# A change to a kernel

A Trainium2 kernel in Tile for eight cores. Each change is traced through the code before it is run; then its result is given, and at the end why.

## The inputs

From the reference program:

~~~python
kernel_name = 'mk_hybrid_d1_jaxref_r8_36182b'
~~~

The reference program's inputs, by name, type and shape, before any split over the cores:

~~~text
L0_attn_a_x: bfloat16 [2, 2048, 128]
L0_attn_a_Wq: bfloat16 [128, 128]
L0_attn_a_bq: bfloat16 [128]
L0_attn_a_Wk: bfloat16 [128, 128]
L0_attn_a_bk: bfloat16 [128]
L0_attn_a_Wv: bfloat16 [128, 128]
L0_attn_a_bv: bfloat16 [128]
L0_attn_a_Wo: bfloat16 [128, 128]
L0_attn_a_bo: bfloat16 [128]
L0_attn_b_W_up: bfloat16 [128, 128]
L0_attn_b_W_v: bfloat16 [128, 128]
L0_attn_b_W_proj: bfloat16 [128, 128]
L0_attn_b_identity: bfloat16 [128]
L0_attn_b_W_scan_raw: bfloat16 [128, 128]
L0_ffn_Wg: bfloat16 [128, 16]
L0_ffn_w1: bfloat16 [16, 128, 512]
L0_ffn_w2: bfloat16 [16, 512, 128]
~~~

## The kernel

This version passes the check below. Parts that the changes do not touch are left out, as marked.

~~~python
import numpy as np
import concourse.bass as bass
import concourse.tile as tile
from concourse import mybir
F32 = mybir.dt.float32
F16 = mybir.dt.float16
BF16 = mybir.dt.bfloat16
ALU = mybir.AluOpType
ACTF = mybir.ActivationFunctionType
AX = mybir.AxisListType
P = 128
CAP = 96
NE = 16
NS = NE * CAP
GROUP = [list(range(8))]
PAD = 64
BIG = 2040.0
def input_shard_spec():
    return {"L0_attn_a_x": ("core_a", None, None)}
def _polar_coeffs(l, n):
    out, u = [], 1.0
    for _ in range(n):
        if l / u >= 1 - 5e-6:
            c = ((15 / 8) / u, (-10 / 8) / u**3, (3 / 8) / u**5)
        else:
            q, r = (3 * l + u) / 4, (l + 3 * u) / 4
            for _ in range(100):
                A = np.array([[l, l**3, l**5, 1], [q, q**3, q**5, -1], [r, r**3, r**5, 1], [u, u**3, u**5, -1]])
# ... lines 29 to 32 left out
        out.append(tuple(float(v) for v in c))
        l = c[0] * l + c[1] * l**3 + c[2] * l**5
        u = 2 - l
    return out
def kernel(tc, ins, outs):
    K(tc, ins, outs).run()
class K:
    def __init__(self, tc, ins, outs):
        self.tc, self.nc, self.out = tc, tc.nc, outs[0]
        self.i = {k.replace("L0_", ""): v for k, v in ins.items()}
    def const(self, arr, name, dt, eng=None):
        nc = self.nc
        t = self.cp.tile(list(arr.shape), dt, name=name)
        np_dt = {F32: np.float32, F16: np.float16, BF16: mybir.dt.np(BF16) if hasattr(mybir.dt, "np") else None}[dt]
        if dt == BF16:
            import ml_dtypes
            np_dt = ml_dtypes.bfloat16
        d = nc.inline_tensor(np.ascontiguousarray(arr.astype(np_dt)), name="c_" + name)
        (eng or nc.sync).dma_start(out=t[:], in_=d[:])
        return t
    def core_const(self, arr, name, dt, idx):
        import ml_dtypes
        nc = self.nc
        t = self.cp.tile(list(arr.shape[1:]), dt, name=name)
        np_dt = {F32: np.float32, F16: np.float16, BF16: ml_dtypes.bfloat16}[dt]
        a2 = np.ascontiguousarray(arr.astype(np_dt).reshape(arr.shape[0], P, -1))
        d = nc.inline_tensor(a2, name="c_" + name)
        o = t[:]
        if len(t.shape) > 2:
            o = o.rearrange({3: "p a b -> p (a b)", 4: "p a b c -> p (a b c)"}[len(t.shape)])
        nc.sync.dma_start(out=o.unsqueeze(1) if False else o, in_=d[bass.ds(idx, 1), :, :].rearrange("o p f -> p (o f)"))
        return t
    def run(self):
        tc, nc = self.tc, self.nc
        pid = nc.partition_id()
        self.pid = pid
        self.j = pid % 4
        with tc.sbuf_pool(name="const", bufs=1) as self.cp, tc.sbuf_pool(name="persist", bufs=1) as self.pp:
            self.setup()
            self.attention()
            self.ffn(self.x1, "f1", self.x2)
            self.scan()
            self.ffn(self.x3, "f2", self.x4)
            self.store()
    def setup(self):
        nc, tc, i = self.nc, self.tc, self.i
        cp, pp = self.cp, self.pp
        nc.scalar.preload_act_table_set("natural_log_exp_and_others")
        xb = i["attn_a_x"]
        self.epsc = pp.tile([P, 1], F32, name="epsc")
        nc.vector.memset(self.epsc[:], 1e-5)
        self.xo = pp.tile([P, 4, P], BF16, name="xo")
        self.xall = pp.tile([P, 16, P], BF16, name="xall")
        self.wnat = pp.tile([P, 8, P], BF16, name="wnat")
        self.bqk = pp.tile([P, 2], BF16, name="bqk")
        self.bvo = pp.tile([P, 2, P], BF16, name="bvo")
        names = ["attn_a_Wq", "attn_a_Wk", "attn_a_Wv", "attn_a_Wo", "attn_b_W_up", "attn_b_W_v", "attn_b_W_proj", "attn_b_W_scan_raw"]
        eye = np.eye(P)
        xv = xb.rearrange("b (p g j) c -> p g j (b c)", g=4, j=4)
        xr = xb.rearrange("b (k p) c -> p k (b c)", p=P)
        nc.scalar.dma_start(out=self.xall[:, 0:4, :], in_=xr[:, 0:4, :])
        nc.sync.dma_start(out=self.xo[:].unsqueeze(2), in_=xv[:, :, bass.ds(self.j, 1), :])
        self.idb = self.const(eye, "idb", BF16)
        nc.scalar.dma_start(out=self.wnat[:, 0, :], in_=i[names[0]][:, :])
        nc.scalar.dma_start(out=self.wnat[:, 1, :], in_=i[names[1]][:, :])
        self.idh = self.const(eye, "idh", F16)
        nc.sync.dma_start(out=self.bqk[:, 0:1], in_=i["attn_a_bq"][:].rearrange("(p o) -> p o", o=1))
        nc.sync.dma_start(out=self.bqk[:, 1:2], in_=i["attn_a_bk"][:].rearrange("(p o) -> p o", o=1))
        hm = np.zeros((P, 4)); hm[np.arange(P), (np.arange(P) % 32) // 8] = 1
        self.hmask = self.const(hm, "hmask", F32)
        nc.scalar.dma_start(out=self.wnat[:, 2, :], in_=i[names[2]][:, :])
        kk, gg, ppn = np.arange(P)[:, None, None], np.arange(4)[None, :, None], np.arange(8)[None, None, :]
        m = np.stack([(16 * ppn + 4 * gg + jj >= kk).astype(np.float32) for jj in range(4)])
        self.mask = self.core_const(m, "mask", BF16, self.j)
        nc.sync.dma_start(out=self.bvo[:, 0, :], in_=i["attn_a_bv"][:].partition_broadcast(P))
        for q in range(1, 4):
            nc.sync.dma_start(out=self.xall[:, 4 * q:4 * q + 4, :], in_=xr[:, 4 * q:4 * q + 4, :])
        nc.sync.dma_start(out=self.wnat[:, 7, :], in_=i[names[7]][:, :])
        self.idf = self.const(eye, "idf", F32)
        E = np.zeros((P, P))
        for c in range(4):
            E[32 * c + 8, 32 * c:32 * c + 32] = 1
        self.Esum = self.const(E, "Esum", F32)
        hs = np.zeros((P, 16)); hs[np.arange(P), np.arange(P) // 8] = 1
        self.hsum = self.const(hs, "hsum", F32)
        for n in range(3, 7):
            nc.sync.dma_start(out=self.wnat[:, n, :], in_=i[names[n]][:, :])
        nc.sync.dma_start(out=self.bvo[:, 1, :], in_=i["attn_a_bo"][:].partition_broadcast(P))
        self.x1 = pp.tile([P, 4, P], F32, name="x1")
        self.x2 = pp.tile([P, 4, P], F32, name="x2")
        self.x3 = pp.tile([P, 4, P], F32, name="x3")
        self.x4 = pp.tile([P, 4, P], BF16, name="x4")
    def setup_late(self):
        nc, tc, i = self.nc, self.tc, self.i
        cp, pp = self.cp, self.pp
        self.w1 = pp.tile([P, NE, 512], BF16, name="w1")
        self.w2 = pp.tile([P, NE, 4, P], BF16, name="w2")
        for q in range(4):
            nc.gpsimd.dma_start(out=self.w1[:, 4 * q:4 * q + 4, :], in_=i["ffn_w1"][4 * q:4 * q + 4].rearrange("e c f -> c e f"))
            nc.gpsimd.dma_start(out=self.w2[:, 4 * q:4 * q + 4], in_=i["ffn_w2"][4 * q:4 * q + 4].rearrange("e (k f) d -> f e k d", f=P))
        wgb = pp.tile([P, NE], BF16, name="wgb")
        nc.sync.dma_start(out=wgb[:], in_=i["ffn_Wg"][:, :])
        self.wg = pp.tile([P, NE], F32, name="wg")
        nc.vector.tensor_copy(out=self.wg[:], in_=wgb[:])
        self.iota_s = self.const(np.broadcast_to(np.arange(NS), (P, NS)), "iota_s", F16, nc.gpsimd)
        self.iota_e = self.const(np.broadcast_to(np.arange(NE), (P, 4, NE)), "iota_e", F32)
        self.iota_k = self.const(np.arange(P)[:, None] + CAP * np.arange(NE)[None, :], "iota_k", F32)
        L = np.triu(np.ones((P, P)), 1)
        self.Lh = self.const(L, "Lh", F16)
        wA = np.zeros((8, 8, P, P)); wB = np.zeros((8, P, 8, 2))
        for c in range(8):
            for r in range(8):
# ... lines 145 to 147 left out
                wB[c, :, r, 1] = (b2 == b and j2 < j)
        eye = np.eye(P)
        self.rA = self.core_const(wA.transpose(0, 2, 1, 3), "rA", F16, self.pid)
        self.rB = self.core_const(wB, "rB", F16, self.pid)
        g = np.arange(P) // 32; d = np.arange(P) % 32
        bo = np.zeros((P, 4)); bo[np.arange(P), g] = 1
        self.bones = self.const(bo, "bones", F16)
        sl = np.zeros((64, 16, P))
        for lm in range(16):
            for gg_ in range(4):
                sl[4 * lm + gg_, lm, 32 * gg_:32 * gg_ + 32] = 1.0 / (lm // 4 + 1)
        self.slm = self.const(sl, "slm", F16)
        sel = np.zeros((P, 4, P))
        for l in range(4):
            sel[32 * l + d, l, np.arange(P)] = 1
        self.sel = self.const(sel, "sel", F16)
        self.bmask = self.const((g[:, None, None] == np.arange(4)[None, :, None]) * np.ones((1, 1, 32)), "bmask", F16)
        def shift(s):
            G, H = np.zeros((P, P)), np.zeros((P, P))
            for gg_ in range(4):
                for dd in range(32):
                    src = gg_ - s
                    if src >= 0:
                        G[32 * src + dd, 32 * gg_ + dd] = 1
                    else:
                        H[32 * (src + 4) + dd, 32 * gg_ + dd] = 1
            return G, H
        self.sh = self.const(np.stack(shift(1) + shift(2), 1), "sh", F16)
        G, H = shift(1)
        sc = np.zeros((4, P, 6, P))
        for jj in range(4):
            for k in range(1, 4):
                sc[jj, :, 2 * k - 2] = eye if jj >= k else G
                sc[jj, :, 2 * k - 1] = 0 if jj >= k else H
        self.shc = self.core_const(sc, "shc", F16, self.j)
        fx = np.ones((4, P, 1)); fx[:2, :32] = 0
        self.fix = self.core_const(fx, "fix", F32, self.j)
        idn = pp.tile([P, 4], BF16, name="idn")
        for gg_ in range(4):
            nc.gpsimd.dma_start(out=idn[32 * gg_:32 * gg_ + 32, :], in_=i["attn_b_identity"][:].rearrange("(l d) -> d l", d=32))
        self.ident = pp.tile([P, 4], F16, name="ident")
        nc.vector.tensor_copy(out=self.ident[:], in_=idn[:])
    def ln(self, pool, x, n, tag, outs):
        nc = self.nc
        st = pool.tile([P, n, 6], F32, name="st_" + tag)
        mv = pool.tile([P, n, 2], F32, name="mv_" + tag)
        rs = pool.tile([P, n], F32, name="rs_" + tag)
        for k in range(n):
            nc.vector.bn_stats(out=st[:, k, :], in_=x[:, k, :])
        for k in range(n):
            nc.vector.bn_aggr(out=mv[:, k, :], in_=st[:, k, :])
        nc.scalar.activation(rs[:], mv[:, :, 1], ACTF.Ln, bias=self.epsc[:])
        nc.scalar.activation(rs[:], rs[:], ACTF.Exp, scale=-0.5)
        for k in range(n):
            for o in outs:
                nc.vector.tensor_scalar(o[:, k, :], x[:, k, :], mv[:, k, 0:1], rs[:, k:k + 1], ALU.subtract, ALU.mult)
    def attention(self):
        nc, tc = self.nc, self.tc
        with tc.sbuf_pool(name="att", bufs=1) as ap, tc.sbuf_pool(name="attp", bufs=4) as ppool:
            self._attention(ap, ppool)
    def _attention(self, ap, ppool):
        nc, tc, pp = self.nc, self.tc, self.pp
        xno = ap.tile([P, 4, P], F16, name="xno")
        xn = ap.tile([P, 16, P], F16, name="xn")
        wT = pp.tile([P, 8, P], BF16, name="wT")
        xnT = ap.tile([P, 16, P], F16, name="xnT")
        xnoT = ap.tile([P, 4, P], F16, name="xnoT")
        kT = ap.tile([P, 2048], F16, name="kT")
        qT = ap.tile([P, 512], F16, name="qT")
        qx = ap.tile([P, 4, 512], F16, name="qx")
        va = ap.tile([P, 16, 16, 10], BF16, name="va")
        wo4 = ap.tile([P, 4, 4, 32], BF16, name="wo4")
        woT = ap.tile([P, 4, P], BF16, name="woT")
        att = ap.tile([P, 4, 512], F16, name="att")
        bqs = ap.tile([P, 2], F32, name="bqs")
        xb = ap.tile([P, 4, P], F32, name="xbo")
        self.wT = wT
        nc.gpsimd.memset(va[:, :, :, 8:9], 1.0)
        nc.gpsimd.memset(wo4[:], 0.0)
        nc.vector.tensor_copy(out=bqs[:], in_=self.bqk[:])
        with tc.psum_pool(name="psx", bufs=1) as pS, tc.psum_pool(name="psm", bufs=2) as pM, \
                tc.manual_schedule(engines={mybir.EngineType.PE}):
            po = [pS.tile([P, 512], F32, name="po%d" % b) for b in range(2)]
            for b in range(2):
                nc.vector.memset(po[b][:], 0.0)
            psv = [pS.tile([P, 2, 512], F32, name="S%d" % b) for b in range(2)]
            def wtrans(n, eng):
                ps = pM.tile([P, 512], BF16, name="ptw", tag="m")
                nc.tensor.transpose(ps[:, 0:P], self.wnat[:, n, :], self.idb[:])
                eng(out=wT[:, n, :], in_=ps[:, 0:P])
            act_copy = lambda out, in_: nc.scalar.copy(out, in_)
            wtrans(0, act_copy)
            wtrans(1, act_copy)
            self.ln(ap, self.xo, 4, "xo", [xno])
            ps = pM.tile([P, 512], F16, name="pto", tag="m")
            for g in range(4):
                nc.tensor.transpose(ps[:, g * P:(g + 1) * P], xno[:, g, :], self.idh[:])
            nc.scalar.copy(xnoT[:].rearrange("p g t -> p (g t)"), ps[:])
            pq = pM.tile([P, 512], F32, name="pq", tag="m")
            nc.tensor.matmul(pq[:], wT[:, 0, :], xnoT[:].rearrange("p g t -> p (g t)"), start=True, stop=True)
            nc.vector.tensor_scalar(qT[:], pq[:], bqs[:, 0:1], float(8 ** -0.5), ALU.add, ALU.mult)
            for s in range(4):
                nc.vector.tensor_scalar(qx[:, s, :], qT[:], self.hmask[:, s:s + 1], None, ALU.mult)
            wtrans(2, act_copy)
            def chunk_ln(q):
                self.ln(ap, self.xall[:, 4 * q:4 * q + 4, :], 4, "xa%d" % q, [xn[:, 4 * q:4 * q + 4, :]])
            def chunk_pe(q):
                ps = pM.tile([P, 512], F16, name="pta", tag="m")
                for k in range(4):
                    nc.tensor.transpose(ps[:, k * P:(k + 1) * P], xn[:, 4 * q + k, :], self.idh[:])
                if q == 0:
                    nc.scalar.copy(xnT[:, 4 * q:4 * q + 4, :].rearrange("p g t -> p (g t)"), ps[:])
                else:
                    nc.vector.tensor_copy(out=xnT[:, 4 * q:4 * q + 4, :].rearrange("p g t -> p (g t)"), in_=ps[:])
            def chunk_kv(q):
                pk = pM.tile([P, 512], F32, name="pk", tag="m")
                nc.tensor.matmul(pk[:], wT[:, 1, :], xnT[:, 4 * q:4 * q + 4, :].rearrange("p g t -> p (g t)"), start=True, stop=True)
                nc.vector.tensor_scalar(kT[:, 512 * q:512 * q + 512], pk[:], bqs[:, 1:2], None, ALU.add)
                pv = pM.tile([P, 4, P], F32, name="pv", tag="m")
                for k in range(4):
                    nc.tensor.matmul(pv[:, k, :], xnT[:, 4 * q + k, :], wT[:, 2, :], start=True, stop=True)
                nc.vector.tensor_tensor(va[:, 4 * q:4 * q + 4, :, 0:8], pv[:].rearrange("p k (h d) -> p k h d", d=8),
                                        self.bvo[:, 0, :].rearrange("p (h d) -> p h d", d=8).unsqueeze(1).to_broadcast([P, 4, 16, 8]), ALU.add)
            chunk_ln(0)
            chunk_pe(0)
            chunk_kv(0)
            chunk_ln(1)
            self.setup_late()
            steps = []
            for u in range(4):
                sp = u % 2
                for kb in range(16):
                    for ss in ([[2 * sp], [2 * sp + 1]] if kb < 8 else [[2 * sp, 2 * sp + 1]]):
                        steps.append((u, kb, ss))
            ns = len(steps)
            pts = {}
            def emit_S(i):
                u, kb, ss = steps[i]
                pr, S, n = u // 2, psv[i % 2], P - 8 * kb
                for si, s in enumerate(ss):
                    for b in range(2):
                        rg = 2 * pr + b
                        rhs = qx[32 * rg:32 * rg + 32, s, :].rearrange("p (g t) -> p g t", g=4)[:, :, 8 * kb:]
                        nc.tensor.matmul(S[:, b, 4 * n * si:4 * n * (si + 1)].rearrange("p (g t) -> p g t", g=4),
                                         kT[32 * rg:32 * rg + 32, kb * P:(kb + 1) * P], rhs, start=True, stop=True,
                                         tile_position=(32 * rg, 0))
            def emit_exp(i):
                u, kb, ss = steps[i]
                S, n, nh = psv[i % 2], P - 8 * kb, 2 * len(ss)
                pt = ppool.tile([P, 1024], BF16, name="pt", tag="pt")
                ptv = pt[:, 0:nh * 4 * n]
                nc.scalar.activation(ptv.rearrange("p (b f) -> p b f", b=2), S[:, :, 0:4 * n * len(ss)], ACTF.Exp)
                band = ptv.rearrange("p (h g t) -> p h g t", h=nh, g=4)[:, :, :, 0:8]
                nc.vector.tensor_tensor(band, band, self.mask[:].unsqueeze(1).to_broadcast([P, nh, 4, 8]), ALU.mult)
                pts[i] = ptv
            def emit_PV(i):
                u, kb, ss = steps[i]
                pr, sp, nh = u // 2, u % 2, 2 * len(ss)
                ptv = pts.pop(i)
                for si, s in enumerate(ss):
                    for b in range(2):
                        h, c = 4 * (2 * pr + b) + s, 2 * b + (s - 2 * sp)
                        nc.tensor.matmul(po[u % 2][32 * c:32 * c + 9, :].rearrange("p (g t) -> p g t", g=4)[:, :, 8 * kb:],
                                         va[:, kb, h, 0:9], ptv.rearrange("p (h g t) -> p h g t", h=nh, g=4)[:, b * len(ss) + si],
                                         start=(kb == 0), stop=(kb == 15), tile_position=(0, 32 * c), skip_group_check=True)
            def norm(u):
                raw = ppool.tile([P, 512], F32, name="raw", tag="raw", bufs=2)
                nc.vector.tensor_copy(out=raw[:], in_=po[u % 2][:])
                yield
                pb = pM.tile([P, 512], F32, name="pb", tag="m")
                nc.tensor.matmul(pb[:], self.Esum[:], raw[:], start=True, stop=True)
                rc = ppool.tile([P, 512], F32, name="rc", tag="rc", bufs=2)
                nc.vector.reciprocal(rc[:], pb[:])
                nc.vector.tensor_tensor(att[:, u, :], raw[:], rc[:], ALU.mult)
                yield
            def side():
                for q in range(1, 4):
                    chunk_pe(q)
                    yield
                    chunk_kv(q)
                    if q < 3:
                        chunk_ln(q + 1)
                    yield
                    yield
                    yield
                yield from self.polar(ap, pM)
                for u in range(4):
                    pr, sp = u // 2, u % 2
                    for c in range(4):
                        h = 4 * (2 * pr + c // 2) + 2 * sp + c % 2
                        nc.gpsimd.tensor_copy(out=wo4[:, u, c, 0:8], in_=self.wnat[:, 3, 8 * h:8 * h + 8])
                for n in (4, 5, 6):
                    wtrans(n, nc.vector.tensor_copy)
                    yield
                ps = pM.tile([P, 512], BF16, name="ptwo", tag="m")
                for u in range(4):
                    nc.tensor.transpose(ps[:, u * P:(u + 1) * P], wo4[:, u].rearrange("p c d -> p (c d)"), self.idb[:])
                nc.vector.tensor_copy(out=woT[:].rearrange("p u d -> p (u d)"), in_=ps[:])
                nc.gpsimd.tensor_tensor(xb[:], self.xo[:], self.bvo[:, 1, :].unsqueeze(1).to_broadcast([P, 4, P]), ALU.add)
                yield
            gens = [side()]
            emit_S(0)
            emit_S(1)
            for i in range(ns):
                emit_exp(i)
                if i + 2 < ns:
                    emit_S(i + 2)
                emit_PV(i)
                for gen in list(gens):
                    if next(gen, self) is self:
                        gens.remove(gen)
                u = steps[i][0]
                if i + 1 == ns or steps[i + 1][0] != u:
                    gens.append(norm(u))
            for gen in gens:
                for _ in gen:
                    pass
            px = pM.tile([P, 4, P], F32, name="px", tag="m")
            for g in range(4):
                for u in range(4):
                    nc.tensor.matmul(px[:, g, :], att[:, u, g * P:(g + 1) * P], woT[:, u, :], start=(u == 0), stop=(u == 3))
            nc.vector.tensor_tensor(self.x1[:], xb[:], px[:], ALU.add)
    def polar(self, ap, pM):
        nc = self.nc
        X = ap.tile([P, P], F32, name="pX0")
        nc.vector.tensor_copy(out=X[:], in_=self.wnat[:, 7, :])
        ones = ap.tile([P, P], F32, name="pones")
        nc.gpsimd.memset(ones[:], 1.0)
        ps = pM.tile([P, 512], F32, name="pp", tag="m")
        nc.tensor.matmul(ps[:, 0:P], X[:], X[:], start=True, stop=True)
        sq = ap.tile([P, P], F32, name="psq")
        nrm = ap.tile([P, 1], F32, name="pnrm")
        nc.scalar.activation(sq[:], ps[:, 0:P], ACTF.Square, accum_out=nrm[:])
        yield
        ps = pM.tile([P, 512], F32, name="pp", tag="m")
        nc.tensor.matmul(ps[:, 0:1], ones[:], nrm[:], start=True, stop=True)
        sc = ap.tile([P, 1], F32, name="psc")
        nc.scalar.activation(sc[:], ps[:, 0:1], ACTF.Ln)
        nc.scalar.activation(sc[:], sc[:], ACTF.Exp, scale=-0.25)
        Xs = ap.tile([P, P], F32, name="pXs")
        nc.vector.tensor_scalar(Xs[:], X[:], sc[:], None, ALU.mult)
        yield
        ps = pM.tile([P, 512], F32, name="pp", tag="m")
        nc.tensor.transpose(ps[:, 0:P], Xs[:], self.idf[:])
        XT = ap.tile([P, P], F32, name="pXT0")
        nc.vector.tensor_copy(out=XT[:], in_=ps[:, 0:P])
        yield
        X = Xs
        for it, (a, b, c) in enumerate(_polar_coeffs(1e-5, 10)):
            ps = pM.tile([P, 512], F32, name="pp", tag="m")
            nc.tensor.matmul(ps[:, 0:P], X[:], X[:], start=True, stop=True)
            A = ap.tile([P, P], F32, name="pA", tag="pA", bufs=2)
            nc.vector.tensor_copy(out=A[:], in_=ps[:, 0:P])
            aI = ap.tile([P, P], F32, name="paI", tag="paI", bufs=2)
            nc.gpsimd.tensor_scalar(aI[:], self.idf[:], a, None, ALU.mult)
            bA = ap.tile([P, P], F32, name="pbA", tag="pbA", bufs=2)
            nc.vector.scalar_tensor_tensor(bA[:], A[:], b, aI[:], ALU.mult, ALU.add)
            yield
            ps = pM.tile([P, 512], F32, name="pp", tag="m")
            nc.tensor.matmul(ps[:, 0:P], A[:], A[:], start=True, stop=True)
            B = ap.tile([P, P], F32, name="pB", tag="pB", bufs=2)
            nc.vector.scalar_tensor_tensor(B[:], ps[:, 0:P], c, bA[:], ALU.mult, ALU.add)
            yield
            ps = pM.tile([P, 512], F32, name="pp", tag="m")
            nc.tensor.matmul(ps[:, 0:P], XT[:], B[:], start=True, stop=True)
            nc.tensor.matmul(ps[:, P:2 * P], B[:], XT[:], start=True, stop=True)
            XX = ap.tile([P, 2, P], F32, name="pXX", tag="pXX", bufs=2)
            nc.vector.tensor_copy(out=XX[:].rearrange("p a b -> p (a b)"), in_=ps[:, 0:2 * P])
            X, XT = XX[:, 0, :], XX[:, 1, :]
            yield
        Wh = ap.tile([P, P], F16, name="pWh")
        nc.vector.tensor_copy(out=Wh[:], in_=X)
        self.Wb = self.pp.tile([P, 4, 4, P], F16, name="Wb")
        for l in range(4):
            ps = pM.tile([P, 512], F32, name="pp", tag="m")
            nc.tensor.matmul(ps[:, 0:P], self.sel[:, l, :], Wh[:], start=True, stop=True)
            nc.vector.tensor_tensor(self.Wb[:, l].rearrange("p m (g d) -> p m g d", g=4),
                                    ps[:, 0:P].rearrange("p (m d) -> p m d", m=4).unsqueeze(2).to_broadcast([P, 4, 4, 32]),
                                    self.bmask[:].unsqueeze(1).to_broadcast([P, 4, 4, 32]), ALU.mult)
            yield
    def ffn(self, x, tag, xo):
        nc, tc = self.nc, self.tc
        with tc.sbuf_pool(name=tag, bufs=1) as ap, tc.psum_pool(name=tag + "ps", bufs=2) as pM, tc.psum_pool(name=tag + "pg", bufs=2) as pH, tc.psum_pool(name=tag + "py", bufs=2) as pY, tc.psum_pool(name=tag + "po", bufs=1) as pO:
            xn32 = ap.tile([P, 4, P], F32, name="xn32")
            xn16 = ap.tile([P, 4, P], F16, name="xn16")
            self.ln(ap, x, 4, tag, [xn32, xn16])
            pt = pM.tile([P, 512], F32, name="pt", tag="m")
            for g in range(4):
                nc.tensor.transpose(pt[:, g * P:(g + 1) * P], xn32[:, g, :], self.idf[:])
            xT = ap.tile([P, 4, P], F32, name="xT")
            nc.vector.tensor_copy(out=xT[:].rearrange("p g t -> p (g t)"), in_=pt[:])
            pl = pM.tile([P, 4, NE], F32, name="pl", tag="m")
            for g in range(4):
                nc.tensor.matmul(pl[:, g, :], xT[:, g, :], self.wg[:], start=True, stop=True)
            t = lambda nm, dt=F32, sh=(4, NE): ap.tile([P] + list(sh), dt, name=nm)
# ... lines 443 to 472 left out
            pc = pM.tile([P, 4, NE], F32, name="pc", tag="m")
# ... lines 474 to 479 left out
            slot = t("slot", sh=(4,))
            nc.vector.scalar_tensor_tensor(slot[:], idx[:], float(CAP), lp[:], ALU.mult, ALU.add)
            over = t("over", sh=(4,))
            nc.vector.tensor_scalar(over[:], lp[:], float(CAP), 2 * BIG, ALU.is_ge, ALU.mult)
            nc.vector.tensor_tensor(slot[:], slot[:], over[:], ALU.max)
            slh = t("slh", F16, (4,))
            nc.vector.tensor_copy(out=slh[:], in_=slot[:])
            ohs = t("ohs", F16, (4, NS))
            for g in range(4):
                nc.vector.tensor_scalar(ohs[:, g, :], self.iota_s[:], slot[:, g:g + 1], None, ALU.is_equal)
            psb = pM.tile([P, 512], F32, name="psb", tag="m")
            for g in range(4):
                nc.tensor.matmul(psb[0:CAP, g * P:(g + 1) * P], slh[:, g:g + 1].to_broadcast([P, CAP]), self.idh[:], start=True, stop=True)
            slb = ap.tile([CAP, 512], F16, name="slb")
            nc.vector.tensor_copy(out=slb[:], in_=psb[0:CAP, :])
            xg = t("xg", F16, (NS,))
            for c in range(NS // 512):
                pg = pM.tile([P, 512], F32, name="pg", tag="m")
                for g in range(4):
                    nc.tensor.matmul(pg[:], xn16[:, g, :], ohs[:, g, c * 512:(c + 1) * 512], start=(g == 0), stop=(g == 3))
                nc.scalar.copy(xg[:, c * 512:(c + 1) * 512], pg[:])
            ohT = ap.tile([CAP, NE, 512], F16, name="ohT")
            y = ap.tile([CAP, NE, P], F16, name="y")
            for e in range(NE):
                nc.vector.tensor_scalar(ohT[:, e, :], slb[:], self.iota_k[0:CAP, e:e + 1], None, ALU.is_equal)
                ph = pH.tile([P, 4, CAP], F32, name="ph", tag="h")
                for k in range(4):
                    nc.tensor.matmul(ph[:, k, :], self.w1[:, e, k * P:(k + 1) * P], xg[:, e * CAP:(e + 1) * CAP], start=True, stop=True)
                h = ap.tile([P, 4, CAP], F16, name="h", tag="h", bufs=3)
                if e % 2:
                    nc.scalar.activation(h[:], ph[:], ACTF.Relu)
                else:
                    nc.vector.tensor_relu(h[:], ph[:])
                py = pY.tile([P, P], F32, name="py", tag="y")
                for k in range(4):
                    nc.tensor.matmul(py[0:CAP, :], h[:, k, :], self.w2[:, e, k, :], start=(k == 0), stop=(k == 3))
                if e % 2:
                    nc.vector.tensor_copy(out=y[:, e, :], in_=py[0:CAP, :])
                else:
                    nc.scalar.copy(y[:, e, :], py[0:CAP, :])
            wv = t("wv", F16, (8, 2 * 64))
            rv = rcv[:].rearrange("p r f -> p r f")
            nc.vector.tensor_tensor(wv[:, :, 0:64], rv[:, :, 64:128], self.rB[:, :, 0:1].to_broadcast([P, 8, 64]), ALU.mult)
            nc.vector.tensor_tensor(wv[:, :, 64:128], rv[:, :, 0:64], self.rB[:, :, 1:2].to_broadcast([P, 8, 64]), ALU.mult)
            pp_ = pM.tile([P, 4, NE], F32, name="pp_", tag="m")
            for r in range(8):
                nc.tensor.matmul(pp_[:], self.rA[:, r, :], rcv[:, r, 128:144].unsqueeze(1).to_broadcast([P, 4, NE]), start=(r == 0), stop=False)
            for r in range(8):
                for k in range(2):
                    nc.tensor.matmul(pp_[:].rearrange("p g e -> p (g e)"), self.idh[:], wv[:, r, 64 * k:64 * k + 64], start=False, stop=(r == 7 and k == 1))
            gm = t("gm")
            nc.vector.tensor_tensor(gm[:], oh, pp_[:], ALU.mult)
            gl = t("gl", sh=(4,))
            nc.vector.tensor_reduce(gl[:], gm[:], AX.X, ALU.add)
            gv = t("gv", sh=(4,))
            nc.vector.scalar_tensor_tensor(gv[:], gl[:], 256.0, gate[:], ALU.is_lt, ALU.mult)
            po = pO.tile([P, 4, P], F32, name="po")
# ... lines 537 to 540 left out
    def combine(self, sp, ps, L, R, new):
        nc = self.nc
        pV, pB, pN = ps
        t = lambda nm, dt, *sh: sp.tile([P] + list(sh), dt, name=nm, tag=nm)
# ... lines 545 to 549 left out
        psS = pV.tile([P, 512], F32, name="psS", tag="s")
        sc = psS[:, 0:64].rearrange("p (l m g) -> p l m g", l=4, m=4)
        pv = pV.tile([P, 4, P], F32, name="pv", tag="v")
# ... lines 553 to 564 left out
        G = psS[:, 64:128].rearrange("p (a m g) -> p a m g", a=4, m=4)
# ... lines 566 to 575 left out
        S = t("sS", F32, 4, 4)
        nc.vector.tensor_reduce(S[:], e[:].rearrange("p l m g -> p l g m"), AX.X, ALU.add)
        T = t("sT", F32, 4, 4, 16)
# ... lines 579 to 593 left out
        pat = pV.tile([64, 512], F16, name="pat", tag="t")
        nc.tensor.transpose(pat[:, 0:P], at[:].rearrange("p l m g -> p (l m g)"), self.idh[:])
        aT = sp.tile([64, P], F16, name="saT", tag="saT")
        nc.vector.tensor_copy(out=aT[:], in_=pat[:, 0:P])
        pn = pN.tile([P, 4, P], F32, name="pn", tag="n")
        nc.tensor.matmul(pn[:], self.idh[:], L, start=True, stop=False)
        for l in range(4):
            pb = pB.tile([P, 4, P], F32, name="pb", tag="b")
# ... lines 602 to 612 left out
    def scan(self):
        nc, tc, pp = self.nc, self.tc, self.pp
        with tc.sbuf_pool(name="scan", bufs=1) as ap, tc.sbuf_pool(name="scw", bufs=2) as sp:
            st = [ap.tile([P, 4, PAD + P], F16, name="st%d" % k) for k in range(2)]
            for s in st:
                nc.vector.tensor_copy(out=s[:, :, 0:PAD], in_=self.ident[:].unsqueeze(2).to_broadcast([P, 4, PAD]))
            q0 = ap.tile([P, 4, P], F16, name="q0")
            vb = ap.tile([P, 4, P], F16, name="vb")
            qa = ap.tile([P, 8, 4, P], F16, name="qa")
            xn = ap.tile([P, 4, P], F16, name="xns")
            xT = ap.tile([P, 4, P], F16, name="xTs")
            wpx = ap.tile([P, 4, P], F16, name="wpx")
            with tc.psum_pool(name="sc0", bufs=2) as pM:
                self.ln(ap, self.x2, 4, "sc", [xn])
                pt = pM.tile([P, 512], F16, name="pt", tag="t")
# ... lines 628 to 630 left out
                for w, dst in ((4, q0), (5, vb)):
                    pq = pM.tile([P, 4, P], F32, name="pq", tag="q")
# ... lines 633 to 641 left out
                wph = ap.tile([P, P], F16, name="wph")
                nc.vector.tensor_copy(out=wph[:], in_=self.wT[:, 6, :])
                pw = pM.tile([P, 4, P], F32, name="pw", tag="q")
# ... lines 645 to 647 left out
                aa = [None] + [ap.tile([P, 4, P], F16, name="aa%d" % k) for k in (1, 2, 3)]
                for k in (1, 2, 3):
                    src = nc.tensor.snap((self.pid // 4) * 4 + (self.pid + (4 - k)) % 4, min_val=0, max_val=7) if False else (self.pid // 4) * 4 + (self.pid + (4 - k)) % 4
                    qs = qa[:, bass.ds(src, 1), :, :].rearrange("p o l t -> p (o l) t")
                    pa = pM.tile([P, 4, P], F32, name="pa", tag="q")
# ... lines 653 to 656 left out
            with tc.psum_pool(name="scv", bufs=1) as pV, tc.psum_pool(name="scb", bufs=3) as pB, tc.psum_pool(name="scn", bufs=2) as pN:
                ps = (pV, pB, pN)
                q1 = ap.tile([P, 4, P], F16, name="q1")
                q1m = ap.tile([P, 4, P], F16, name="q1m")
                self.combine(sp, ps, aa[1][:], q0[:], q1[:])
                self.combine(sp, ps, aa[3][:], aa[2][:], q1m[:])
                fx = ap.tile([P, 4], F32, name="fx")
# ... lines 664 to 667 left out
                for s in (1, 2):
                    c = st[cur]
                    pl = pN.tile([P, 4, P], F32, name="plf", tag="n")
                    nc.tensor.matmul(pl[:], self.sh[:, 2 * s - 2, :], c[:, :, PAD:], start=True, stop=False)
                    nc.tensor.matmul(pl[:], self.sh[:, 2 * s - 1, :], c[:, :, PAD - 1:PAD + P - 1], start=False, stop=True)
                    lf = sp.tile([P, 4, P], F16, name="lf", tag="lf")
# ... lines 674 to 682 left out
            qv = ap.tile([P, 4, P], F16, name="qv")
            nc.vector.tensor_tensor(qv[:], st[cur][:, :, PAD:], vb[:], ALU.mult)
            with tc.psum_pool(name="scy", bufs=1) as pY:
                for g in range(4):
                    py = pY.tile([P, 512], F32, name="py%d" % g)
# ... lines 688 to 690 left out
    def store(self):
        nc, tc = self.nc, self.tc
        with tc.sbuf_pool(name="fin", bufs=1) as ap:
            ev = ap.tile([P, 8, 512], BF16, name="ev")
            with tc.collective(replica_groups=GROUP, shared_outs=[ev[:]], sems=1) as cc:
                (sem,) = cc.sems
                cc.remote_dma_broadcast_einops(ev[:], self.x4[:].rearrange("p g c -> p (g c)"), remote_sem=sem, repeat="R p f -> S p R f")
                cc.wait_inc(sem, 16, acquire=[ev[:]])
            ov = self.out.rearrange("b (p g j) c -> b j p g c", g=4, j=4)
            for b in range(2):
                for j in range(4):
                    (nc.sync if j % 2 else nc.scalar).dma_start(out=ov[b, j], in_=ev[:, 4 * b + j, :].rearrange("p (g c) -> p g c", g=4))
~~~

## The check

Each version is built for the chip and then run in the instruction-level simulator with its race detector on. The run must end, and the outputs must be finite and agree with the reference within bounds. A version can fail by a data race, a semaphore race, a deadlock, NaN or inf, wrong values, a read of memory that it has not written, or a refusal by the build. The simulator fills memory that was never written with NaN and refuses most reads of bytes that still belong to an earlier tile. Tile gives a tile its slot at its first write; tiles of one tag take their slots in the order in which the code first writes them, while other ready work may be reordered; a deadlock over slots is found when the kernel is built. The race detector takes semaphore waits and drains, with what follows from them, as order. Queue order serves between TensorE's matmuls and transposes, except in the row-tile case below; on another engine it does not order a compute instruction's write after an earlier compute instruction's read, whatever the distance. It also counts as data races, when nothing orders them, two engines on one PSUM bank and 32-partition quadrant, reads included; two matmuls from different row tiles of one tiling mode into one bank and quadrant; and two Pool instructions in which different Q7 cores both read or both write the same 16 partitions, the cores being counted from each operand's start partition. A wait on an engine's compute instruction covers its earlier compute instructions. Most reads of SBUF or PSUM bytes last written under another tensor's name are refused, padding included.

## Change 1, to the kernel above

~~~diff
--- before.py
+++ after.py
@@ -68,8 +68,9 @@
         self.pid = pid
         self.j = pid % 4
         with tc.sbuf_pool(name="const", bufs=1) as self.cp, tc.sbuf_pool(name="persist", bufs=1) as self.pp:
-            self.setup()
-            self.attention()
+            with tc.manual_schedule(engines={mybir.EngineType.SP, mybir.EngineType.PE}):
+                self.setup()
+                self.attention()
             self.ffn(self.x1, "f1", self.x2)
             self.scan()
             self.ffn(self.x3, "f2", self.x4)
@@ -77,7 +78,6 @@
     def setup(self):
         nc, tc, i = self.nc, self.tc, self.i
         cp, pp = self.cp, self.pp
-        nc.scalar.preload_act_table_set("natural_log_exp_and_others")
         xb = i["attn_a_x"]
         self.epsc = pp.tile([P, 1], F32, name="epsc")
         nc.vector.memset(self.epsc[:], 1e-5)
@@ -90,21 +90,23 @@
         eye = np.eye(P)
         xv = xb.rearrange("b (p g j) c -> p g j (b c)", g=4, j=4)
         xr = xb.rearrange("b (k p) c -> p k (b c)", p=P)
-        nc.scalar.dma_start(out=self.xall[:, 0:4, :], in_=xr[:, 0:4, :])
+        self.idb = self.const(eye, "idb", BF16, nc.scalar)
+        nc.scalar.dma_start(out=self.wnat[:, 0, :], in_=i[names[0]][:, :])
         nc.sync.dma_start(out=self.xo[:].unsqueeze(2), in_=xv[:, :, bass.ds(self.j, 1), :])
-        self.idb = self.const(eye, "idb", BF16)
-        nc.scalar.dma_start(out=self.wnat[:, 0, :], in_=i[names[0]][:, :])
+        nc.scalar.dma_start(out=self.xall[:, 0:1, :], in_=xr[:, 0:1, :])
+        self.idh = self.const(eye, "idh", F16)
         nc.scalar.dma_start(out=self.wnat[:, 1, :], in_=i[names[1]][:, :])
-        self.idh = self.const(eye, "idh", F16)
+        nc.scalar.preload_act_table_set("natural_log_exp_and_others")
         nc.sync.dma_start(out=self.bqk[:, 0:1], in_=i["attn_a_bq"][:].rearrange("(p o) -> p o", o=1))
         nc.sync.dma_start(out=self.bqk[:, 1:2], in_=i["attn_a_bk"][:].rearrange("(p o) -> p o", o=1))
         hm = np.zeros((P, 4)); hm[np.arange(P), (np.arange(P) % 32) // 8] = 1
         self.hmask = self.const(hm, "hmask", F32)
-        nc.scalar.dma_start(out=self.wnat[:, 2, :], in_=i[names[2]][:, :])
+        nc.sync.dma_start(out=self.wnat[:, 2, :], in_=i[names[2]][:, :])
+        nc.sync.dma_start(out=self.xall[:, 1:4, :], in_=xr[:, 1:4, :])
+        nc.sync.dma_start(out=self.bvo[:, 0, :], in_=i["attn_a_bv"][:].partition_broadcast(P))
         kk, gg, ppn = np.arange(P)[:, None, None], np.arange(4)[None, :, None], np.arange(8)[None, None, :]
         m = np.stack([(16 * ppn + 4 * gg + jj >= kk).astype(np.float32) for jj in range(4)])
         self.mask = self.core_const(m, "mask", BF16, self.j)
-        nc.sync.dma_start(out=self.bvo[:, 0, :], in_=i["attn_a_bv"][:].partition_broadcast(P))
         for q in range(1, 4):
             nc.sync.dma_start(out=self.xall[:, 4 * q:4 * q + 4, :], in_=xr[:, 4 * q:4 * q + 4, :])
         nc.sync.dma_start(out=self.wnat[:, 7, :], in_=i[names[7]][:, :])
@@ -125,16 +127,10 @@
     def setup_late(self):
         nc, tc, i = self.nc, self.tc, self.i
         cp, pp = self.cp, self.pp
-        self.w1 = pp.tile([P, NE, 512], BF16, name="w1")
-        self.w2 = pp.tile([P, NE, 4, P], BF16, name="w2")
-        for q in range(4):
-            nc.gpsimd.dma_start(out=self.w1[:, 4 * q:4 * q + 4, :], in_=i["ffn_w1"][4 * q:4 * q + 4].rearrange("e c f -> c e f"))
-            nc.gpsimd.dma_start(out=self.w2[:, 4 * q:4 * q + 4], in_=i["ffn_w2"][4 * q:4 * q + 4].rearrange("e (k f) d -> f e k d", f=P))
-        wgb = pp.tile([P, NE], BF16, name="wgb")
+        wgb = self.wgb = pp.tile([P, NE], BF16, name="wgb")
         nc.sync.dma_start(out=wgb[:], in_=i["ffn_Wg"][:, :])
         self.wg = pp.tile([P, NE], F32, name="wg")
-        nc.vector.tensor_copy(out=self.wg[:], in_=wgb[:])
-        self.iota_s = self.const(np.broadcast_to(np.arange(NS), (P, NS)), "iota_s", F16, nc.gpsimd)
+        self.iota_s = self.const(np.broadcast_to(np.arange(NS), (P, NS)), "iota_s", F16)
         self.iota_e = self.const(np.broadcast_to(np.arange(NE), (P, 4, NE)), "iota_e", F32)
         self.iota_k = self.const(np.arange(P)[:, None] + CAP * np.arange(NE)[None, :], "iota_k", F32)
         L = np.triu(np.ones((P, P)), 1)
@@ -182,11 +178,19 @@
         self.shc = self.core_const(sc, "shc", F16, self.j)
         fx = np.ones((4, P, 1)); fx[:2, :32] = 0
         self.fix = self.core_const(fx, "fix", F32, self.j)
-        idn = pp.tile([P, 4], BF16, name="idn")
+        idn = self.idn = pp.tile([P, 4], BF16, name="idn")
         for gg_ in range(4):
-            nc.gpsimd.dma_start(out=idn[32 * gg_:32 * gg_ + 32, :], in_=i["attn_b_identity"][:].rearrange("(l d) -> d l", d=32))
+            nc.sync.dma_start(out=idn[32 * gg_:32 * gg_ + 32, :], in_=i["attn_b_identity"][:].rearrange("(l d) -> d l", d=32))
         self.ident = pp.tile([P, 4], F16, name="ident")
-        nc.vector.tensor_copy(out=self.ident[:], in_=idn[:])
+        self.w1 = pp.tile([P, NE, 512], BF16, name="w1")
+        self.w2 = pp.tile([P, NE, 4, P], BF16, name="w2")
+        for q in range(4):
+            nc.sync.dma_start(out=self.w1[:, 4 * q:4 * q + 4, :], in_=i["ffn_w1"][4 * q:4 * q + 4].rearrange("e c f -> c e f"))
+            nc.sync.dma_start(out=self.w2[:, 4 * q:4 * q + 4], in_=i["ffn_w2"][4 * q:4 * q + 4].rearrange("e (f k) d -> f e k d", k=4))
+    def late_casts(self):
+        nc = self.nc
+        nc.vector.tensor_copy(out=self.wg[:], in_=self.wgb[:])
+        nc.vector.tensor_copy(out=self.ident[:], in_=self.idn[:])
     def ln(self, pool, x, n, tag, outs):
         nc = self.nc
         st = pool.tile([P, n, 6], F32, name="st_" + tag)
@@ -225,8 +229,7 @@
         nc.gpsimd.memset(va[:, :, :, 8:9], 1.0)
         nc.gpsimd.memset(wo4[:], 0.0)
         nc.vector.tensor_copy(out=bqs[:], in_=self.bqk[:])
-        with tc.psum_pool(name="psx", bufs=1) as pS, tc.psum_pool(name="psm", bufs=2) as pM, \
-                tc.manual_schedule(engines={mybir.EngineType.PE}):
+        with tc.psum_pool(name="psx", bufs=1) as pS, tc.psum_pool(name="psm", bufs=2) as pM:
             po = [pS.tile([P, 512], F32, name="po%d" % b) for b in range(2)]
             for b in range(2):
                 nc.vector.memset(po[b][:], 0.0)
@@ -243,42 +246,50 @@
             for g in range(4):
                 nc.tensor.transpose(ps[:, g * P:(g + 1) * P], xno[:, g, :], self.idh[:])
             nc.scalar.copy(xnoT[:].rearrange("p g t -> p (g t)"), ps[:])
+            nc.vector.tensor_scalar(bqs[:, 0:1], self.bqk[:, 0:1], float(8 ** -0.5), None, ALU.mult)
+            nc.vector.tensor_copy(out=bqs[:, 1:2], in_=self.bqk[:, 1:2])
             pq = pM.tile([P, 512], F32, name="pq", tag="m")
             nc.tensor.matmul(pq[:], wT[:, 0, :], xnoT[:].rearrange("p g t -> p (g t)"), start=True, stop=True)
-            nc.vector.tensor_scalar(qT[:], pq[:], bqs[:, 0:1], float(8 ** -0.5), ALU.add, ALU.mult)
+            nc.scalar.activation(qT[:], pq[:], ACTF.Identity, bias=bqs[:, 0:1], scale=float(8 ** -0.5))
+            wtrans(2, act_copy)
+            def chunk_ln(k0, k1):
+                self.ln(ap, self.xall[:, k0:k1, :], k1 - k0, "xa%d" % k0, [xn[:, k0:k1, :]])
+            def chunk_pe(k0, k1):
+                ps = pM.tile([P, 512], F16, name="pta", tag="m")
+                for k in range(k0, k1):
+                    nc.tensor.transpose(ps[:, (k - k0) * P:(k - k0 + 1) * P], xn[:, k, :], self.idh[:])
+                o, i_ = xnT[:, k0:k1, :].rearrange("p g t -> p (g t)"), ps[:, 0:(k1 - k0) * P]
+                if k0 == 0:
+                    nc.scalar.copy(o, i_)
+                else:
+                    nc.vector.tensor_copy(out=o, in_=i_)
+            def chunk_kv(k0, k1):
+                n = k1 - k0
+                pk = pM.tile([P, 512], F32, name="pk", tag="m")
+                nc.tensor.matmul(pk[:, 0:n * P], wT[:, 1, :], xnT[:, k0:k1, :].rearrange("p g t -> p (g t)"), start=True, stop=True)
+                if k0 == 0:
+                    nc.scalar.activation(kT[:, k0 * P:k1 * P], pk[:, 0:n * P], ACTF.Identity, bias=bqs[:, 1:2])
+                else:
+                    nc.vector.tensor_scalar(kT[:, k0 * P:k1 * P], pk[:, 0:n * P], bqs[:, 1:2], None, ALU.add)
+                pv = pM.tile([P, 4, P], F32, name="pv", tag="m")
+                for k in range(n):
+                    nc.tensor.matmul(pv[:, k, :], xnT[:, k0 + k, :], wT[:, 2, :], start=True, stop=True)
+                nc.vector.tensor_tensor(va[:, k0:k1, :, 0:8], pv[:, 0:n].rearrange("p k (h d) -> p k h d", d=8),
+                                        self.bvo[:, 0, :].rearrange("p (h d) -> p h d", d=8).unsqueeze(1).to_broadcast([P, n, 16, 8]), ALU.add)
+            chunk_ln(0, 1)
+            chunk_pe(0, 1)
             for s in range(4):
                 nc.vector.tensor_scalar(qx[:, s, :], qT[:], self.hmask[:, s:s + 1], None, ALU.mult)
-            wtrans(2, act_copy)
-            def chunk_ln(q):
-                self.ln(ap, self.xall[:, 4 * q:4 * q + 4, :], 4, "xa%d" % q, [xn[:, 4 * q:4 * q + 4, :]])
-            def chunk_pe(q):
-                ps = pM.tile([P, 512], F16, name="pta", tag="m")
-                for k in range(4):
-                    nc.tensor.transpose(ps[:, k * P:(k + 1) * P], xn[:, 4 * q + k, :], self.idh[:])
-                if q == 0:
-                    nc.scalar.copy(xnT[:, 4 * q:4 * q + 4, :].rearrange("p g t -> p (g t)"), ps[:])
-                else:
-                    nc.vector.tensor_copy(out=xnT[:, 4 * q:4 * q + 4, :].rearrange("p g t -> p (g t)"), in_=ps[:])
-            def chunk_kv(q):
-                pk = pM.tile([P, 512], F32, name="pk", tag="m")
-                nc.tensor.matmul(pk[:], wT[:, 1, :], xnT[:, 4 * q:4 * q + 4, :].rearrange("p g t -> p (g t)"), start=True, stop=True)
-                nc.vector.tensor_scalar(kT[:, 512 * q:512 * q + 512], pk[:], bqs[:, 1:2], None, ALU.add)
-                pv = pM.tile([P, 4, P], F32, name="pv", tag="m")
-                for k in range(4):
-                    nc.tensor.matmul(pv[:, k, :], xnT[:, 4 * q + k, :], wT[:, 2, :], start=True, stop=True)
-                nc.vector.tensor_tensor(va[:, 4 * q:4 * q + 4, :, 0:8], pv[:].rearrange("p k (h d) -> p k h d", d=8),
-                                        self.bvo[:, 0, :].rearrange("p (h d) -> p h d", d=8).unsqueeze(1).to_broadcast([P, 4, 16, 8]), ALU.add)
-            chunk_ln(0)
-            chunk_pe(0)
-            chunk_kv(0)
-            chunk_ln(1)
+            chunk_kv(0, 1)
+            chunk_ln(1, 4)
             self.setup_late()
             steps = []
-            for u in range(4):
-                sp = u % 2
+            for us in ((0, 1), (2,), (3,)):
                 for kb in range(16):
-                    for ss in ([[2 * sp], [2 * sp + 1]] if kb < 8 else [[2 * sp, 2 * sp + 1]]):
-                        steps.append((u, kb, ss))
+                    for u in us:
+                        sp = u % 2
+                        for ss in ([[2 * sp], [2 * sp + 1]] if kb < 8 else [[2 * sp, 2 * sp + 1]]):
+                            steps.append((u, kb, ss))
             ns = len(steps)
             pts = {}
             def emit_S(i):
@@ -321,15 +332,15 @@
                 nc.vector.tensor_tensor(att[:, u, :], raw[:], rc[:], ALU.mult)
                 yield
             def side():
-                for q in range(1, 4):
-                    chunk_pe(q)
-                    yield
-                    chunk_kv(q)
+                cks = ((1, 4), (4, 8), (8, 12), (12, 16))
+                for q, ck in enumerate(cks):
+                    chunk_pe(*ck)
+                    yield 1.0
+                    chunk_kv(*ck)
                     if q < 3:
-                        chunk_ln(q + 1)
-                    yield
-                    yield
-                    yield
+                        chunk_ln(*cks[q + 1])
+                    yield (2.0 if q == 0 else 5.0)
+                self.late_casts()
                 yield from self.polar(ap, pM)
                 for u in range(4):
                     pr, sp = u // 2, u % 2
@@ -345,7 +356,7 @@
                 nc.vector.tensor_copy(out=woT[:].rearrange("p u d -> p (u d)"), in_=ps[:])
                 nc.gpsimd.tensor_tensor(xb[:], self.xo[:], self.bvo[:, 1, :].unsqueeze(1).to_broadcast([P, 4, P]), ALU.add)
                 yield
-            gens = [side()]
+            gens, now = [[0.0, side()]], 0.0
             emit_S(0)
             emit_S(1)
             for i in range(ns):
@@ -353,14 +364,19 @@
                 if i + 2 < ns:
                     emit_S(i + 2)
                 emit_PV(i)
+                u, kb, ss = steps[i]
+                now += 0.05 + len(ss) * 8 * (P - 8 * kb) * 0.00084
                 for gen in list(gens):
-                    if next(gen, self) is self:
-                        gens.remove(gen)
-                u = steps[i][0]
-                if i + 1 == ns or steps[i + 1][0] != u:
-                    gens.append(norm(u))
+                    if gen[0] <= now:
+                        d = next(gen[1], self)
+                        if d is self:
+                            gens.remove(gen)
+                        else:
+                            gen[0] = now + (d or 2.0)
+                if kb == 15:
+                    gens.append([now, norm(u)])
             for gen in gens:
-                for _ in gen:
+                for _ in gen[1]:
                     pass
             px = pM.tile([P, 4, P], F32, name="px", tag="m")
             for g in range(4):
@@ -504,7 +520,7 @@
                 nc.vector.tensor_scalar(ohT[:, e, :], slb[:], self.iota_k[0:CAP, e:e + 1], None, ALU.is_equal)
                 ph = pH.tile([P, 4, CAP], F32, name="ph", tag="h")
                 for k in range(4):
-                    nc.tensor.matmul(ph[:, k, :], self.w1[:, e, k * P:(k + 1) * P], xg[:, e * CAP:(e + 1) * CAP], start=True, stop=True)
+                    nc.tensor.matmul(ph[:, k, :], self.w1[:, e, k:512:4], xg[:, e * CAP:(e + 1) * CAP], start=True, stop=True)
                 h = ap.tile([P, 4, CAP], F16, name="h", tag="h", bufs=3)
                 if e % 2:
                     nc.scalar.activation(h[:], ph[:], ACTF.Relu)
~~~

### Trace

1. Hunks in order.
 - `run`: SP and PE go under `manual_schedule` for `setup` and `attention`.
 - `setup`: table preload moves later; loads of `idb`, `wnat`, `xall` (now 0:1 and 1:4) and `bvo` change queue or order.
 - `setup_late`: `w1`, `w2`, `iota_s`, `idn` move to `nc.sync`; `w2` uses `"e (f k) d -> f e k d"`; the casts of `wgb` and `idn` move to `late_casts`.
 - `_attention`: `bqs[:, 0:1]` is pre-scaled; `qT` and the first `kT` piece come from `ACTF.Identity`; chunks become (0,1), (1,4), (4,8), (8,12), (12,16), all in tag "m".
 - `steps`: u=0 and u=1 interleave per kb.
 - `side` and the main loop: generators run on a clock `now`.
 - `ffn`: stationary operand `self.w1[:, e, k:512:4]`.

2. SP order. Can an SP DMA block a later one for ever? The destinations are const and persist tiles with bufs=1, each first written here from DRAM, so none waits for a compute engine to free a slot. `self.xall[:, 0:1, :]` and `[:, 1:4, :]` with q=1..3 cover blocks 0..15. Nothing is lost.

3. The FFN weights. `w2[f, e, k, :]` now holds row 4f+k. The slice `k:512:4` gives columns k, k+4, ..., k+508: 128 of them, column f being 4f+k. Then `h[f, k]` meets row 4f+k of w2. The sum over f and k is the same; the stationary step of 4 elements lies along the free dimension and is legal. Consistent.

4. Bias and scale. The Trainium skill's ScalarE page gives `func(scale * in + bias)`. With `bqs[:, 0:1] = bq * 8**-0.5` and scale 8**-0.5, the result is (pq + bq)·8**-0.5, the old value. `bqs` column 1 is copied again unchanged before `kT` uses it. `qx` is formed from `qT` after that activation. Values agree.

5. Late casts. `late_casts()` runs in `side` before `polar`, after `setup_late()` has issued the loads of `wgb` and `idn`. `self.wg` and `self.ident` are read in `ffn` and `scan`, traced after attention. Written before read.

6. Accumulators under interleaving. u=0 uses `po[0]`, u=1 `po[1]`. Within one bank, c = 2b + (s − 2sp) runs over 0..3, one group per quadrant, and the kb=0 matmul with `start` covers all 512 columns. Could u=2 overwrite `po[0]` before `norm(0)` copies it? The kb=15 steps are 46 (u=0) and 47 (u=1). `norm(0)` is appended at i=46 with time `now`, and its copy is traced at i=47. The first PV of u=2 is at i=48. `norm(1)` copies at i=48, and u=3 comes much later. Closed.

7. Row tiles. `emit_S` uses row group 2·pr + b and bank b. Row groups change in a bank only from u=1 to u=2, and `emit_exp(i)` reads the bank before `emit_S(i + 2)` rewrites it, so the read's dependency stands between. Closed.

8. Now `kT`. The question: is every key block written before the S matmul that reads it is traced? Before the loop, `chunk_kv(0, 1)` writes only `kT[:, 0:128]`, block kb=0. Blocks 1..3 come from `chunk_kv(1, 4)`, called in `side` after `yield 1.0`. The step list starts: 0 (u0, kb0, [0]), 1 (u0, kb0, [1]), 2 (u1, kb0, [2]), 3 (u1, kb0, [3]), 4 (u0, kb1, [0]). Step 4 is the first to read block 1, and `emit_S(4)` is traced in iteration i=2, before that iteration visits the generators.

9. The clock by hand. Each kb=0 step adds 0.05 + 1·8·128·0.00084 = 0.91016.
 - i=0: emit_S(2); `now` = 0.91016; `side` is due at 0.0, runs `chunk_pe(1, 4)`, yields 1.0, next due at 1.91016.
 - i=1: emit_S(3); `now` = 1.82032; 1.91016 <= 1.82032 is false, so `side` does not run.
 - i=2: `emit_S(4)` reads `kT[0:32, 128:256]` for b=0 and `kT[32:64, 128:256]` for b=1; only afterwards `now` = 2.73048 and `chunk_kv(1, 4)` runs.

10. Could a dependency put the write first? Tile takes dependencies from trace order, so the `kT[:, 128:512]` write becomes a write after this read. PE is also on a manual schedule, so the S matmuls of step 4 precede the `pk` matmul of chunk (1,4) in its order. The read comes first on every schedule. No other line writes `kT`, and the tile is the single `kT` of pool "att", which no earlier pool's tile preceded there in the printed code. The bytes were never written.

11. The later chunks, for completeness.
 - (4,8): `chunk_pe` at i=5 (now 5.35), `chunk_kv` at i=7 (now 7.07); first S of kb=4 is step 16, traced at i=14. In time.
 - (8,12): kv at i=16; kb=8 is step 32, traced at i=30. In time.
 - (12,16): kv at i=26; kb=12 is step 40, traced at i=38. In time.
 - `va` block 1: written at i=2, first PV use at i=4. In time.

 Only the first hand-over is late, by one iteration.

12. Left-out lines in `ffn`, `scan`, `combine`, `setup_late` and `_polar_coeffs` are not judged; the finding does not rest on them. The certain fault is the stationary operand of step 4's S matmul, 128 columns of `kT` that nothing has written. The forecast is a read of never-written memory. NaN in the scores would be its consequence and ranks behind it.

Verdict before the run: it reads memory that it has not written, or goes out of bounds (chance of passing: 4 in 100).

### Result

The version read memory that it had not written, or went out of bounds.

~~~text
concourse.bass_interp.WorkerFailure: Worker process crashed during simulation: 1 (exit code 1), 2 (exit code 1), 3 (exit code 1), 4 (exit code 1), 5 (exit code 1), 6 (exit code 1), 7 (exit code 1), 8 (exit code 1)
Worker 1 raised RuntimeError: Attempt to read data for sbuf tensor kT_164 (id: 28) accessed memory that's uninitialized
(The other workers' errors are in this exception's `raised`, and on stderr.)
~~~

## Trying a fix

Steps 8 to 10 found this fault: the message's `kT_164` is the tile `kT`, whose columns 128:256 `emit_S(4)` reads in i=2 before `chunk_kv(1, 4)` writes them in that same iteration. The repair brings that write into i=1; only the first `yield 1.0` is too long.

~~~diff
--- before.py
+++ after.py
@@ -336,5 +336,5 @@
                 for q, ck in enumerate(cks):
                     chunk_pe(*ck)
-                    yield 1.0
+                    yield (0.5 if q == 0 else 1.0)
                     chunk_kv(*ck)
                     if q < 3:
~~~

`side` is next due at 0.91016 + 0.5 = 1.41016, below 1.82032, so `chunk_kv(1, 4)` is traced in i=1, before `emit_S(4)`. Later chunks move earlier: kv of (4,8), (8,12) and (12,16) at i=6, 15 and 25, against first reads traced at i=14, 30 and 38. No tile or byte is added, and each tag "m" tile is still used up between yields. What remains is a fault in the reordered loads or left-out lines that the crash hid. Chance of passing: 87 in 100.

The patched version passed the check.

The run confirms that tracing the first `chunk_kv(1, 4)` at i=1 ends the fault; the patched version was not run on a chip. The patch cures it: the write now precedes the read. It gives up one trip of spacing between `chunk_pe(1, 4)` and `chunk_kv(1, 4)` and keeps the rest of the change, whose hunks no run tested alone. Calling both before the loop would also put the write first.

## Why change 1 failed

The deciding rule comes from the code and the result: dependencies follow trace order, so a read traced before every write of its bytes waits for none of them and finds them unwritten. Before the change, `chunk_kv(0)` ran ahead of the loop and filled 512 columns, key blocks 0 to 3. By the same code a chip would score 128 keys from leftover bytes, so it is harmed too (not run).

The trace in hindsight. The forecast was right, and by the true cause. Steps 8 to 10 decided it, and they hold. The patched version passed with the rest of this change in place, though its later `chunk_kv` calls each come one trip earlier; so, for the simulator, the rest need not fail the check. Step 12 set the left-out lines aside, and the verdict did not rest on them.

To carry over. When chunk work is handed out between the steps of a loop, by a running clock or by a count, work out by hand in which trip each block's write is traced, and check that it comes before the first read of that block. Count a prefetched read at the trip that traces it.
